# Start-up of the GNN gate pipeline: the first low-half subtraction moves to VectorE, and the first ScalarE and TensorE steps are reordered

A Trainium2 kernel in raw Bass, reviewed for correctness before it was run.

## The reference

~~~python
import numpy as np
import jax
import jax.numpy as jnp
def _softmax(x, axis=-1):
    return jax.nn.softmax(x, axis=axis)
def _gelu(x):
    return jax.nn.gelu(x, approximate=True)
def _silu(x):
    return jax.nn.silu(x)
def _sigmoid(x):
    return jax.nn.sigmoid(x)
def _layernorm(x, axis=-1, eps=1e-05):
    m = jnp.mean(x, axis=axis, keepdims=True)
    v = jnp.var(x, axis=axis, keepdims=True)
    return (x - m) / jnp.sqrt(v + eps)
def _scatter_add(tgt, idx, src, axis=0):
    return tgt.at[idx].add(src)
def _segment_sum(src, seg, n):
    return jax.ops.segment_sum(src, seg, n)
kernel_name = 'mk_gnn_ffn_d1_gnn_r8_6c62c5'
def setup_inputs(seed: int=0):
    np.random.seed(seed)
    _w = jnp.asarray
    def _rec_inputs():
        import jax
        import jax.numpy as jnp
        _gk = jax.random.key(seed)
        x = -6.415e-05 + 1 * jax.random.normal(jax.random.fold_in(_gk, 1), (1250, 1024), jnp.float32)
        src = jax.random.randint(jax.random.fold_in(_gk, 2), (20000,), 0, 1250, jnp.int32)
        dst = jnp.minimum((1250 * jax.random.uniform(jax.random.fold_in(_gk, 3), (20000,)) ** 2.0).astype(jnp.int32), 9999)
        _o = jnp.argsort(dst, stable=True)
        src = src[_o]
        dst = dst[_o]
        edge_type_8 = jax.random.randint(jax.random.fold_in(_gk, 12), (20000,), 0, 8, jnp.int32)
        return (x, src, dst, edge_type_8)
    x, src, dst, edge_type_8 = _rec_inputs()
    def _L0_gnn_setup():
        import jax, jax.numpy as jnp
        import numpy as np
        N, D, R, E = (1250, 1024, 8, 10000)
        def _rgcn(x, edge_index, edge_type, weight, root, bias):
            src, dst = (edge_index[0], edge_index[1])
            msgs = x[src]
            out = x @ root + bias
            n = x.shape[0]
            for r in range(weight.shape[0]):
                mask = (edge_type == r).astype(x.dtype)
                sums = jax.ops.segment_sum(msgs * mask[:, None], dst, num_segments=n)
                cnt = jax.ops.segment_sum(mask, dst, num_segments=n)
                mean = sums / jnp.maximum(cnt, 1.0)[:, None]
                out = out + mean @ weight[r]
            return out
        key = jax.random.key(seed)
        ks = jax.random.split(key, 8)
        s = 1.0 / np.sqrt(D)
        x = jax.random.normal(ks[0], (N, D), dtype=jnp.float32)
        edge_index = jax.random.randint(ks[1], (2, E), 0, N, dtype=jnp.int64)
        edge_type = jax.random.randint(ks[2], (E,), 0, R, dtype=jnp.int64)
        weight = jax.random.normal(ks[3], (R, D, D), dtype=jnp.float32) * s
        root = jax.random.normal(ks[4], (D, D), dtype=jnp.float32) * s
        bias = jnp.zeros((D,), dtype=jnp.float32)
        w_gate = jax.random.normal(ks[5], (2 * D, D), dtype=jnp.float32) * (1.0 / np.sqrt(2 * D))
        b_gate = jnp.zeros((D,), dtype=jnp.float32)
        return {'x': x, 'edge_index': edge_index, 'edge_type': edge_type, 'weight': weight, 'root': root, 'bias': bias, 'w_gate': w_gate, 'b_gate': b_gate}
    _L0_gnn_all = _L0_gnn_setup()
    _L0_gnn_in = {k: v for k, v in _L0_gnn_all.items() if k in ('weight', 'root', 'bias', 'w_gate', 'b_gate')}
    del _L0_gnn_all
    def _L0_ffn_setup():
        import jax, jax.numpy as jnp
        import numpy as np
        import math
        E = 16
        TOP_K = 2
        D = 1024
        F = 512
        SH = 256
        key = jax.random.key(seed)
        ks = jax.random.split(key, 10)
        s = lambda k, shape, fan: jax.random.normal(k, shape, jnp.float32) / np.sqrt(fan)
        return {'x': jax.random.normal(ks[0], (32, 256, D), jnp.float32), 'gate_w': s(ks[1], (E, D), D), 'up_w': s(ks[2], (E, F, D), D), 'up_b': s(ks[3], (E, F), D), 'gw': s(ks[4], (E, F, D), D), 'gb': s(ks[5], (E, F), D), 'down_w': s(ks[6], (E, D, F), F), 'down_b': s(ks[7], (E, D), F), 'sh_gate_w': s(ks[8], (SH, D), D), 'sh_up_w': s(ks[9], (SH, D), D), 'sh_down_w': s(jax.random.fold_in(key, 11), (D, SH), SH)}
    _L0_ffn_all = _L0_ffn_setup()
    _L0_ffn_in = {k: v for k, v in _L0_ffn_all.items() if k in ('gate_w', 'up_w', 'up_b', 'gw', 'gb', 'down_w', 'down_b', 'sh_gate_w', 'sh_up_w', 'sh_down_w')}
    del _L0_ffn_all
    return {'x': x, 'src': src, 'dst': dst, 'edge_type_8': edge_type_8, 'L0_gnn_weight': _L0_gnn_in['weight'], 'L0_gnn_root': _L0_gnn_in['root'], 'L0_gnn_bias': _L0_gnn_in['bias'], 'L0_gnn_w_gate': _L0_gnn_in['w_gate'], 'L0_gnn_b_gate': _L0_gnn_in['b_gate'], 'L0_ffn_gate_w': _L0_ffn_in['gate_w'], 'L0_ffn_up_w': _L0_ffn_in['up_w'], 'L0_ffn_up_b': _L0_ffn_in['up_b'], 'L0_ffn_gw': _L0_ffn_in['gw'], 'L0_ffn_gb': _L0_ffn_in['gb'], 'L0_ffn_down_w': _L0_ffn_in['down_w'], 'L0_ffn_down_b': _L0_ffn_in['down_b'], 'L0_ffn_sh_gate_w': _L0_ffn_in['sh_gate_w'], 'L0_ffn_sh_up_w': _L0_ffn_in['sh_up_w'], 'L0_ffn_sh_down_w': _L0_ffn_in['sh_down_w']}
def reference(x, src, dst, edge_type_8, L0_gnn_weight, L0_gnn_root, L0_gnn_bias, L0_gnn_w_gate, L0_gnn_b_gate, L0_ffn_gate_w, L0_ffn_up_w, L0_ffn_up_b, L0_ffn_gw, L0_ffn_gb, L0_ffn_down_w, L0_ffn_down_b, L0_ffn_sh_gate_w, L0_ffn_sh_up_w, L0_ffn_sh_down_w):
    import jax
    import jax.numpy as jnp
    def _L0_gnn_ref(x, edge_index, edge_type, weight, root, bias, w_gate, b_gate):
        import jax, jax.numpy as jnp
        import numpy as np
        N, D, R, E = (1250, 1024, 8, 10000)
        def _rgcn(x, edge_index, edge_type, weight, root, bias):
            src, dst = (edge_index[0], edge_index[1])
            msgs = x[src]
            out = x @ root + bias
            n = x.shape[0]
            for r in range(weight.shape[0]):
                mask = (edge_type == r).astype(x.dtype)
                sums = jax.ops.segment_sum(msgs * mask[:, None], dst, num_segments=n)
                cnt = jax.ops.segment_sum(mask, dst, num_segments=n)
                mean = sums / jnp.maximum(cnt, 1.0)[:, None]
                out = out + mean @ weight[r]
            return out
        u = _rgcn(x, edge_index, edge_type, weight, root, bias)
        z = jnp.concatenate([u, x], axis=1) @ w_gate + b_gate
        h = jnp.tanh(u) * z + x * (1.0 - z)
        return h
    def _L0_ffn_ref(x, gate_w, up_w, up_b, gw, gb, down_w, down_b, sh_gate_w, sh_up_w, sh_down_w):
        import jax, jax.numpy as jnp
        import numpy as np
        import math
        E = 16
        TOP_K = 2
        D = 1024
        F = 512
        SH = 256
        B, S, Dm = x.shape
        h = x.reshape(-1, Dm)
        T = h.shape[0]
        scores = jax.nn.sigmoid(h @ gate_w.T)
        cap = math.ceil(T / E * TOP_K)
        topk_score, topk_ids = jax.lax.top_k(scores.T, cap)
        xin = h[topk_ids]
        up = jnp.einsum('ecd,efd->ecf', xin, up_w) + up_b[:, None, :]
        g = jnp.einsum('ecd,efd->ecf', xin, gw) + gb[:, None, :]
        eo = jax.nn.silu(g) * up
        eo = jnp.einsum('ecf,edf->ecd', eo, down_w) + down_b[:, None, :]
        flat = (eo * topk_score[..., None]).reshape(-1, Dm)
        out = jnp.zeros_like(h).at[topk_ids.reshape(-1)].add(flat)
        out = out.reshape(B, S, Dm)
        shared = jax.nn.silu(jnp.einsum('bsd,fd->bsf', x, sh_gate_w)) * jnp.einsum('bsd,fd->bsf', x, sh_up_w)
        shared = jnp.einsum('bsf,df->bsd', shared, sh_down_w)
        return out + shared
    edge_index = jnp.stack([src, dst])
    x = x + _L0_gnn_ref(_layernorm(x, axis=-1), edge_index, edge_type_8, L0_gnn_weight, L0_gnn_root, L0_gnn_bias, L0_gnn_w_gate, L0_gnn_b_gate)
    x = x + _L0_ffn_ref(_layernorm(x, axis=-1)[None], L0_ffn_gate_w, L0_ffn_up_w, L0_ffn_up_b, L0_ffn_gw, L0_ffn_gb, L0_ffn_down_w, L0_ffn_down_b, L0_ffn_sh_gate_w, L0_ffn_sh_up_w, L0_ffn_sh_down_w)[0]
    return x
_drawn_inputs = setup_inputs
def setup_inputs(seed=0):
    import zlib
    import numpy as np
    out = dict(_drawn_inputs(seed))
    spreads = {'L0_gnn_bias': (0.0, 0.1), 'L0_gnn_b_gate': (0.0, 0.1)}
    factors = {'L0_ffn_up_b': 8.0, 'L0_ffn_gb': 7.76, 'L0_ffn_down_b': 3.391}
    for name, (base, spread) in spreads.items():
        noise = np.random.default_rng([zlib.crc32(name.encode()), seed]).standard_normal(out[name].shape)
        drawn = base * np.exp(spread * noise) if base else spread * noise
        out[name] = jnp.asarray(drawn.astype(out[name].dtype))
    for name, factor in factors.items():
        out[name] = (out[name] * factor).astype(out[name].dtype)
    return out
~~~

## The kernel before

This version passed the check below.

Parts that the change does not touch are left out, as marked.

~~~python
import concourse.bass as bass
from concourse import mybir
from contextlib import ExitStack
FP32 = mybir.dt.float32
FP16 = mybir.dt.float16
I32 = mybir.dt.int32
U32 = mybir.dt.uint32
ALU = mybir.AluOpType
ACT = mybir.ActivationFunctionType
AX_X = mybir.AxisListType.X
P = 128
N = 1250
D = 1024
NT = -(-N // P)
NP = NT * P
LAST = N - (NT - 1) * P
KD = D // P
HALF = D // 2
R = 8
E = 20000
EPART = 125
ECOL = E // EPART
GROUP = 2 * P
NG = (E + NT * (GROUP - 1)) // GROUP
ST = 2 * NG
NX = 16
F = 512
KF = F // P
SH = 256
KS = SH // P
CAP = -(-2 * N // NX)
REST = CAP - P
REST2 = 2 * REST
TOP8 = -(-CAP // 8)
EPS = 1e-5
WSC = 64.0
SSC = 1024.0
HALVES = 2 * (R + 3)
M_ROOT, M_GX, M_GU = 2 * R, 2 * R + 2, 2 * R + 4
CW = 2
CPH = KD // CW
COUNT_MAT = 3
TQ = NP // 5
TRIO = 80
SUNITS = KS * (NP // TQ)
MARK = -1.0e30
def build(nc, x, src, dst, etype, wall, bias, b_gate, gate_wT, upT, up_b, gT, gb, downT, down_b,
          sgT, suT, sdT, out):
    ctx = ExitStack()
    with ctx:
        FIXED = 196608
        MEM = ctx.enter_context(nc.sbuf_tensor("mem", [P, (FIXED + 16128) // 2], FP16))
# ... lines 53 to 67 left out
        XT, ZX, ACC, WB, WST, RING = 0, 40960, 81920, 122880, 155648, 163840
# ... lines 69 to 142 left out
        SLOTS = off
# ... lines 144 to 158 left out
        EST = ACC + 2 * 2 * 3 * 4096 * 2
# ... lines 160 to 173 left out
        A_LOW = CAP + REST
        a_t = at(XT + 31744, [2, 4, 160], FP32)
        eo = at(ZX, [2, 2, D], FP32)
        PT = [ctx.enter_context(nc.psum_tensor(f"pt{i}", [P, D], FP16))[:, :] for i in range(2)]
        PU = [ctx.enter_context(nc.psum_tensor(f"pu{i}", [P, 512], FP32))[:, :] for i in range(2)]
        PG = [[ctx.enter_context(nc.psum_tensor(f"pg{i}{j}", [P, 512], FP32))[:, :] for j in range(2)] for i in range(2)]
        y_tab = nc.dram_tensor("y_tab", [R * NP, 2 * D], FP16, kind="Internal").ap()
        rec_tab = nc.dram_tensor("rec_tab", [P * ST, 4], I32, kind="Internal").ap()
        rinv_tab = nc.dram_tensor("rinv_tab", [NP * R, 1], FP32, kind="Internal").ap()
        h_tab = nc.dram_tensor("h_tab", [NP, 2 * D], FP16, kind="Internal").ap()
        sem = lambda name: ctx.enter_context(nc.semaphore(name))
# ... lines 185 to 216 left out
        def wait(eng, s, value):
            if not isinstance(value, int) or value > 0:
                eng.wait_ge(s, value)
        def there(t):
            return not isinstance(t, int) or 0 <= t < NT
        def row(v, t):
            return v[:, t, :] if isinstance(t, int) else v[:, bass.ds(t, 1), :].rearrange("p a n -> p (a n)")
        def cols(v, first, n):
# ... lines 225 to 251 left out
        PR = [rest_rows(bank) for bank in PU]
# ... lines 253 to 255 left out
        def _(sp):
# ... lines 257 to 290 left out
            def sp_body(mat, store):
                for h in range(2):
                    m = mat * 2 + h
                    for qq in range(2):
                        for b in range(2):
# ... lines 296 to 299 left out
                            n = (m + 1) * CPH + q
                            if isinstance(n, int) and n + 2 >= HALVES * CPH:
                                continue
                            sp.wait_ge(w_hi, n + 1)
# ... lines 304 to 312 left out
            for t in range(NT):
                sp.dma_start(acc[:, t, :], bias.partition_broadcast(P)).then_inc(bias_in, 16)
            with sp.Fori(1, R) as mat:
                sp_body(mat, True)
# ... lines 317 to 327 left out
            def step(s, j, half):
                if there(s + 2):
                    t = s + 2
                    wait(sp, x1_set, s + 1)
                    sp.dma_start(xt2[:, j], x[t * P:(t + 1) * P, :] if isinstance(t, int) else x[bass.ds(t * P, P), :]
                                 ).then_inc(x2_in[j], 16)
                if there(s - 1):
                    t = s - 1
                    sp.wait_ge(h_hi, s)
# ... lines 337 to 361 left out
            def expert_chunks(e, par):
                for c in range(6):
                    if not (isinstance(e, int) and c < 4):
                        sp.wait_ge(est_hi, e * 6 + c)
                        sp.wait_ge(est_lo, e * 6 + c)
# ... lines 367 to 378 left out
        def _(pool):
# ... lines 380 to 397 left out
            own(g.memset(rec0, 0))
            g.memset(rec0[:, :, 1:2], -1).then_inc(rec0_set, 1)
            pool.wait_ge(rec0_set, 1)
            pool.dma_start(rec_tab.rearrange("(p t) f -> p (t f)", p=P),
                           rec0.rearrange("p t f -> p (t f)")).then_inc(rec0_out, 16)
            pool.wait_ge(rec0_out, 16)
            pool.wait_ge(pos_set, 1)
            for c in range(ECOL):
                pool.indirect_dma_start(rec_tab, bass.IndirectOffsetOnAxis(e_row[:, c:c + 1], 0),
                                        e_rec[:, c, :], None).then_inc(rec_out, 16)
            pool.wait_ge(rec_out, 16 * ECOL)
            pool.dma_start(rec.rearrange("p t f -> p (t f)"),
                           rec_tab.rearrange("(p t) f -> p (t f)", p=P)).then_inc(rec_in, 16)
            pool.wait_ge(rinv_set, 1)
            pool.dma_start(rinv_tab.rearrange("(d p r) f -> p d (r f)", d=NT, p=P),
                           rinv.rearrange("p (d r) -> p d r", r=R)).then_inc(rinv_out, 16)
            pool.wait_ge(rinv_out, 16)
            for T in range(ST):
                pool.indirect_dma_start(s_all[:, T:T + 1], None, rinv_tab,
                                        bass.IndirectOffsetOnAxis(rec[:, T, 3:4], 0)).then_inc(s_in, 16)
            pool.wait_ge(y_out[0], 16 * R * 2 * 5)
            pool.wait_ge(y_out[1], 16 * R * 2 * 5)
            pool.wait_ge(tables_used, 1)
            for T in range(ST):
                if T >= 8:
                    pool.wait_ge(grp_done, NG + (T - 8) // 2 + 1)
                pool.indirect_dma_start(ring[:, T % 8].rearrange("p a n -> p (a n)"), None, y_tab,
                                        bass.IndirectOffsetOnAxis(rec[:, T, 0:1], 0)).then_inc(row_in[T % 8], 16)
            pool.wait_ge(acc_all, 1)
            def step(s, j, half):
                if there(s + 2):
                    t = s + 2
                    pool.wait_ge(u_hi, s + 3)
                    g.tensor_tensor(out=up_pair[:, j, 1], in0=row(acc, t), in1=up_pair[:, j, 0],
                                    op=ALU.subtract).then_inc(u_lo, 1)
                if there(s + 1):
                    t = s + 1
                    pool.wait_ge(xn_set, s + (NT + 2))
                    g.tensor_tensor(out=xt2[:, 1 - j], in0=xt2[:, 1 - j], in1=xn2[:, 1 - j],
                                    op=ALU.add).then_inc(xx_set, 1)
                    pool.wait_ge(tanh_set, s + 2)
                    g.tensor_tensor(out=row(acc, t), in0=row(acc, t), in1=xn2[:, 1 - j],
                                    op=ALU.subtract).then_inc(d_set, 1)
                if there(s - 1):
                    t = s - 1
                    pool.wait_ge(h_hi, s)
                    g.tensor_tensor(out=h_pair[:, 1 - j, 1], in0=row(acc, t), in1=h_pair[:, 1 - j, 0],
                                    op=ALU.subtract).then_inc(h_lo, 1)
            steps(pool, step)
            def low(c):
                pool.wait_ge(est_hi, c + 4)
                w = ew[:, 0, :, c * 2048:(c + 1) * 2048]
                g.tensor_tensor(out=w[:, 1], in0=est[:, c % 2], in1=w[:, 0], op=ALU.subtract).then_inc(est_lo, 1)
            pool.wait_ge(db_hi, 1)
            g.tensor_tensor(out=db[32:32 + NX], in0=db32[32:32 + NX], in1=db[32:32 + NX], op=ALU.subtract).then_inc(db_lo, 1)
            pool.wait_ge(db_lo, 1)
            def shared_unit(i):
                pool.wait_ge(su_t, 3 * i + 3)
                pool.wait_ge(su_p, i + 1)
                t_ = s_t[:, i % 2]
                own(g.tensor_tensor(out=t_[:, 1], in0=t_[:, 0], in1=t_[:, 1], op=ALU.mult))
# ... lines 459 to 461 left out
                g.tensor_tensor(out=sact[:, 1, c, n * TQ:(n + 1) * TQ], in0=t_[:, 1],
                                in1=sact[:, 0, c, n * TQ:(n + 1) * TQ], op=ALU.subtract).then_inc(sa_lo, 1)
            for i in range(SUNITS):
                shared_unit(i)
# ... lines 466 to 501 left out
        def _(act):
            s = nc.scalar
            def split_n(n, ordinal, buf, q, b):
                act.wait_ge(wst_in[b], 16 * (ordinal + 1))
                ks = slice(q * CW, q * CW + CW) if isinstance(q, int) else bass.ds(q * CW, CW)
                s.activation(wb[:, buf, 0, ks, :], wst[:, b], ACT.Copy, scale=WSC).then_inc(w_hi, 1)
            def norm(t):
                if t % 2 == 0:
# ... lines 510 to 514 left out
                act.wait_ge(xn_set, t + 1)
                s.activation(xnp[:, t % 2, 0], xn32[:, t % 2], ACT.Copy).then_inc(xn_hi, 1)
            def evac_xT(t):
                act.wait_ge(xt_done, t + 1)
                s.activation(xT[:, 0, :, t * P:(t + 1) * P], PT[0].rearrange("p (k c) -> p k c", k=KD),
                             ACT.Copy).then_inc(xT_hi, 1)
            def evac_y(m, q, j):
                u = m * 10 + q * 2 + j
                act.wait_ge(unit_done, u + 1)
                wait(act, y_out[j], 16 * (m * 5 + q))
                s.activation(yst[:, j, 0], PU[j], ACT.Copy, scale=1.0 / WSC).then_inc(y_hi, 1)
            norm(0)
            for n in range(2):
# ... lines 528 to 534 left out
            for t in range(2, NT + 2):
# ... lines 536 to 539 left out
                if t + 1 < NT:
                    norm(t + 1)
                if t % 2 and u // 2 < CPH:
                    split_n(None, 2 + u // 4, 1, u // 2, u // 2 % 2)
            def rel_columns(Q, par):
                v_ = s_rel[:, Q * 8:Q * 8 + 8] if isinstance(Q, int) else s_rel[:, bass.ds(Q * 8, 8)]
                s.activation(rel8[:, par], v_, ACT.Copy).then_inc(rel8_set, 1)
            def scale_rows(Q, par, i):
                act.wait_ge(rel8_set, Q + 1)
                for st in range(2):
                    b = i * 2 + st
                    act.wait_ge(row_in[b], Q * 16 + 16)
                    for h in range(2):
                        act.wait_ge(row_set, Q * 16 + (b * 2 + h + 1))
                        s.activation(row_t[:, h], ring[:, b, 0, h * HALF:(h + 1) * HALF], ACT.Copy,
                                     scale=rel8[:, par, b:b + 1]).then_inc(row_scaled, 1)
            def body(mat, evac, halves=(0, 1)):
                for h in halves:
                    m = mat * 2 + h
                    def pair(q, qq, b):
# ... lines 560 to 562 left out
                        else:
                            Q = (m - 2 * R) * 5 + q
# ... lines 565 to 568 left out
                            act.wait_ge(unit_done, m * 10 + q * 2 + 1)
                        if b is not None and not (isinstance(m, int) and m + 1 >= HALVES):
                            split_n(None, (m + 1) * 2 + qq, (h + 1) % 2, q, b)
                        if not evac:
                            scale_rows(Q + 1, 1 - par, 0)
                            scale_rows(Q + 1, 1 - par, 1)
                    with act.Fori(0, 2) as qq:
                        for b in range(2):
                            pair(qq * 2 + b, qq, b)
                    pair(4, 2, None)
            body(0, True, (1,))
            with act.Fori(1, R) as mat:
                body(mat, True)
            act.wait_ge(tables_used, 1)
            rel_columns(0, 0)
            scale_rows(0, 0, 0)
            scale_rows(0, 0, 1)
            body(R, False)
            body(R + 1, False)
            for i in range(6):
                if i == 2:
                    rel_columns(21, 1)
                scale_rows(20 + (i + 2) // 4, (i + 2) // 4, (i + 2) % 4)
                if i == 0:
                    act.wait_ge(unit_done, M_GU * 10)
                if i % 2 == 0:
                    n = (HALVES - 1) * CPH + i // 2
                    split_n(n, n // 2, 1, i // 2, n % 2)
            split_n(n + 1, (n + 1) // 2, 1, CPH - 1, (n + 1) % 2)
            act.wait_ge(acc_all, 1)
            def step(s_, j, half):
                if there(s_ + 1):
                    act.wait_ge(tu_done, s_ + 2)
                    wait(act, mm_done, s_)
                    for a in range(2):
                        ins = s.activation(uT[:, 1 - j, a], PT[a].rearrange("p (k c) -> p k c", k=KD), ACT.Copy)
                    ins.then_inc(uT_set, 1)
                if there(s_ + 2):
                    wait(act, tu_done, s_ + 1)
                    s.activation(up_pair[:, j, 0], row(acc, s_ + 2), ACT.Copy).then_inc(u_hi, 1)
                if there(s_ + 1):
                    t = s_ + 1
                    act.wait_ge(x2_in[1 - j], (half + (j + 1)) * 16)
                    wait(act, xx_set, s_)
                    wait(act, d_set, s_)
                    s.activation(xn2[:, 1 - j], xt2[:, 1 - j], ACT.Identity, scale=col(rstd, t),
                                 bias=col(nmr, t)).then_inc(xn_set, 1)
                    act.wait_ge(u_lo, s_ + 2)
                    s.activation(row(acc, t), row(acc, t), ACT.Tanh).then_inc(tanh_set, 1)
                if there(s_ - 2):
                    act.wait_ge(th_done, s_ - 1)
                    for a in range(2):
                        ins = s.activation(cols(xT[:, a], (s_ - 2) * P, P), PT[a].rearrange("p (k c) -> p k c", k=KD),
                                           ACT.Copy)
                    ins.then_inc(hT_set, 1)
                if there(s_ - 1):
                    act.wait_ge(h_set, s_)
                    wait(act, th_done, s_ - 2)
                    wait(act, h_out[1 - j], (half + (j - 1)) * 16)
                    s.activation(h_pair[:, 1 - j, 0], row(acc, s_ - 1), ACT.Copy).then_inc(h_hi, 1)
            steps(act, step, -2, NT)
            act.wait_ge(mm_done, NT)
            act.wait_ge(sh_in, 48)
            for c in range(3):
                s.activation(sw[:, 0, c, :], sh_stage[:, c], ACT.Copy, scale=WSC).then_inc(est_hi, 1)
            steps(act, step, NT)
            def high(c):
                if c == 0:
                    act.wait_ge(est_lo, 3)
                act.wait_ge(est_in[c % 2], (c // 2 + 1) * 16)
                s.activation(est[:, c % 2], est[:, c % 2], ACT.Copy, scale=WSC).then_inc(est_sc, 1)
                act.wait_ge(est_sc, c + 1)
                s.activation(ew[:, 0, 0, c * 2048:(c + 1) * 2048], est[:, c % 2], ACT.Copy).then_inc(est_hi, 1)
            act.wait_ge(db_in, 16)
            s.activation(db32, db32, ACT.Copy, scale=WSC).then_inc(db_sc, 1)
            act.wait_ge(db_sc, 1)
            s.activation(db, db32, ACT.Copy).then_inc(db_hi, 1)
            act.wait_ge(sc_used, 1)
            s.activation(sc[:, 0:N], sc[:, 0:N], ACT.Tanh, scale=0.5).then_inc(tanh_sc, 1)
            act.wait_ge(tanh_sc, 1)
            s.activation(sc[:, 0:N], sc[:, 0:N], ACT.Identity, bias=1.0).then_inc(sig_set, 1)
            for i in range(SUNITS):
# ... lines 651 to 654 left out
                s.activation(t_[:, 0], g_[:, 0:TQ], ACT.Tanh, scale=0.5 / WSC).then_inc(su_t, 1)
                s.activation(t_[:, 1], g_[:, 0:TQ], ACT.Copy, scale=0.5 / WSC).then_inc(su_t, 1)
                s.activation(t_[:, 2], u_[:, 0:TQ], ACT.Copy, scale=1.0 / WSC).then_inc(su_t, 1)
                act.wait_ge(su_t, 3 * i + 1)
                s.activation(t_[:, 0], t_[:, 0], ACT.Identity, bias=1.0).then_inc(su_p, 1)
# ... lines 660 to 662 left out
                c, n = divmod(i, NP // TQ)
                s.activation(sact[:, 0, c, n * TQ:(n + 1) * TQ], t_[:, 1], ACT.Copy).then_inc(sa_hi, 1)
            act.wait_ge(sa_lo, SUNITS)
            for i in range(2 * NT):
                act.wait_ge(sd_done, i + 1)
                wait(act, sd_set, i - 1)
                s.activation(sd_b[:, i % 2], PU[i % 2], ACT.Copy, scale=1.0 / WSC).then_inc(sd_t, 1)
            act.wait_ge(top_set, 1)
            s.activation(top_f[:, 1, 0:CAP], top_v[0:NX, 0:CAP], ACT.Tanh, scale=0.5)
# ... lines 672 to 674 left out
            act.wait_ge(sd_set, 2 * NT)
            s.activation(smask, sc_work, ACT.Copy).then_inc(mask_hi, 1)
            def evac_xg(e, par, pr=PR):
                act.wait_ge(xgT_done, e + 1)
                s.activation(xgT[:, par, 0, :, 0:P], PT[0].rearrange("p (k c) -> p k c", k=KD), ACT.Copy)
                s.activation(xgT[:, par, 0, :, P:CAP], pr[0][:, :, 0:REST], ACT.Copy).then_inc(xgT_hi, 1)
            def expert(e, par, half, last):
                def gate_up(j):
# ... lines 683 to 690 left out
                def a_high(j):
                    act.wait_ge(a_set, e * 4 + (j + 1))
                    s.activation(a_pair[:, par, j, 0:CAP], a_t[:, j % 2, 3, 0:CAP], ACT.Copy).then_inc(a_hi, 1)
                def next_w(c):
                    if last:
# ... lines 696 to 698 left out
                    act.wait_ge(stage_in[(c + 2 * par) % 4], (half * 3 + ((c + 6 * par) // 4 + 1)) * 16)
                    s.activation(ew[:, 1 - par, 0, c * 2048:(c + 1) * 2048], stage[(c + 2 * par) % 4], ACT.Copy,
                                 scale=WSC).then_inc(est_hi, 1)
                s.activation(sco_e[:, par:par + 1], col(sco[:, 0], e), ACT.Copy).then_inc(sco_set, 1)
                for j in range(4):
                    gate_up(j)
# ... lines 705 to 710 left out
                for h in range(2):
                    next_w(3 + h)
                    act.wait_ge(dn_done, e * 4 + (h + 1))
                    wait(act, eo_out, e * 48 - 48)
                    s.activation(eo[:, par, 0, h * HALF:(h + 1) * HALF], PG[1][h], ACT.Copy,
                                 scale=sco_e[:, par:par + 1]).then_inc(dn_a, 1)
                next_w(5)
# ... lines 718 to 722 left out
        def _(pe):
            mm = nc.tensor.matmul
            def product(ps, lhs, rhs, ks, first=True, last=True):
                ks = range(ks) if isinstance(ks, int) else ks
                for i, k in enumerate(ks):
                    for a, b in ((0, 0), (0, 1), (1, 0)):
                        ins = mm(ps, lhs(a, k), rhs(b, k), start=first and i == 0 and (a, b) == (0, 0),
                                 stop=last and i == len(ks) - 1 and (a, b) == (1, 0))
                return ins
            def unit(m, h, q, j, between=None):
# ... lines 733 to 754 left out
            def sum_group(Q, i, base):
# ... lines 756 to 758 left out
                for h in range(2):
                    for s in range(2):
                        b = i * 2 + s
                        for c in range(2):
                            ins = mm(PG[i % 2][h], stile[:, b], ring[:, b, c, h * HALF:(h + 1) * HALF],
                                     start=s == 0 and c == 0, stop=s == 1 and c == 1)
                ins.then_inc(grp_done, 1)
            def body(mat, group=None, m0=0, halves=(0, 1)):
# ... lines 767 to 797 left out
                unit(0, 0, t // 2, t % 2)
            transpose_x(0)
            for t in range(1, NT):
                transpose_x(t)
                first_unit(t - 1)
            first_unit(NT - 1)
            pe.wait_ge(tot_set, 1)
            mm(PG[0][0][:, 0:NT], tri[0:EPART], tot16[0:EPART, 0:NT], start=True, stop=True)
            mm(PG[0][0][:, 16:16 + NT], ones16[0:EPART], tot16[0:EPART, 0:NT],
               start=True, stop=True).then_inc(prefix_done, 1)
            body(0, halves=(1,))
            with pe.Fori(1, COUNT_MAT) as mat:
                body(mat)
            with pe.Fori(COUNT_MAT, COUNT_MAT + 2) as mat:
                body(mat, count_group, COUNT_MAT * 2)
            tail(count_group)
            with pe.Fori(COUNT_MAT + 2, R) as mat:
                body(mat)
            body(R, sum_group, 2 * R)
            body(R + 1, sum_group, 2 * R)
            tail(sum_group)
            pe.wait_ge(acc_all, 1)
            pe.wait_ge(w_hi, HALVES * CPH)
            pe.wait_ge(w_lo, HALVES * CPH)
            def transpose_pair(pair):
                for a in range(2):
                    for k in range(KD):
                        ins = nc.tensor.transpose(PT[a][:, k * P:(k + 1) * P], pair[:, a, k * P:(k + 1) * P], ident)
                return ins
            def step(s, j, half):
                if there(s + 1):
                    pe.wait_ge(u_hi, s + 2)
                    pe.wait_ge(u_lo, s + 2)
                    wait(pe, hT_set, s - 2)
                    transpose_pair(up_pair[:, 1 - j]).then_inc(tu_done, 1)
                def gate_half(h):
                    if h == 0:
                        pe.wait_ge(uT_set, s + 1)
                        wait(pe, z_set, s - 1)
                    return product(PG[j][h], lambda a, k: uT[:, j, a, k, :], lambda b, k: wb[:, h, b, k, :], KD)
                if there(s):
                    gate_half(0)
                if there(s - 2):
                    pe.wait_ge(h_hi, s - 1)
                    pe.wait_ge(h_lo, s - 1)
                    if there(s + 1):
                        pe.wait_ge(uT_set, s + 2)
                    wait(pe, hT_set, s - 2)
                    transpose_pair(h_pair[:, j]).then_inc(th_done, 1)
                if there(s):
                    gate_half(1).then_inc(mm_done, 1)
                if there(s - 2):
                    pe.wait_ge(hT_set, s - 1)
                    wait(pe, sc_set, s - 2)
                    pe.wait_ge(gw_lo, 2)
                    product(PU[0][0:TRIO, 0:P], lambda a, k: gw[:, a, k, :],
                            lambda b, k: cols(xT[:, b, k, :], (s - 2) * P, P), KD).then_inc(sc_done, 1)
            steps(pe, step)
            pe.wait_ge(est_hi, 2)
            pe.wait_ge(est_lo, 2)
            pe.wait_ge(sc_set, NT)
            for i in range(SUNITS):
                c, n = divmod(i, NP // TQ)
                wait(pe, su_t, 3 * (i - 1))
                for w in range(2):
                    ins = product(PG[i % 2][w][:, 0:TQ], lambda a, k: sw[:, a, w, k * SH + c * P:k * SH + (c + 1) * P],
                                  lambda b, k: xT[:, b, k, n * TQ:(n + 1) * TQ], KD)
                ins.then_inc(su_done, 1)
            pe.wait_ge(est_hi, 3)
            pe.wait_ge(est_lo, 3)
            for i in range(2 * NT):
                t, h = divmod(i, 2)
                pe.wait_ge(sa_hi, SUNITS - NP // TQ + (t * P // TQ + 1))
# ... lines 871 to 945 left out
        def _(dve_):
# ... lines 947 to 959 left out
            def split(m1, buf, q, b, ordinal):
                dve_.wait_ge(w_hi, m1 * CPH + q + 1)
                ks = slice(q * CW, q * CW + CW) if isinstance(q, int) else bass.ds(q * CW, CW)
                v.scalar_tensor_tensor(out=wb[:, buf, 1, ks, :], in0=wst[:, b], scalar=WSC, in1=wb[:, buf, 0, ks, :],
                                       op0=ALU.mult, op1=ALU.subtract).then_inc(w_lo, 1)
            def x_stats(t):
                dve_.wait_ge(x_in[t], 16)
# ... lines 967 to 974 left out
            def norm_low(t):
                dve_.wait_ge(xn_hi, t + 1)
                wait(dve_, xt_done, t - 1)
                v.tensor_tensor(xnp[:, t % 2, 1], xn32[:, t % 2], xnp[:, t % 2, 0], ALU.subtract).then_inc(xn_lo, 1)
            def evac_xT(t):
                dve_.wait_ge(xt_done, t + 1)
                v.tensor_copy(xT[:, 1, :, t * P:(t + 1) * P],
                              PT[1].rearrange("p (k c) -> p k c", k=KD)).then_inc(xT_lo, 1)
            def evac_y(m, t, j):
                dve_.wait_ge(y_hi, m * 10 + t + 1)
                v.scalar_tensor_tensor(out=yst[:, j, 1], in0=PU[j], scalar=1.0 / WSC, in1=yst[:, j, 0],
                                       op0=ALU.mult, op1=ALU.subtract).then_inc(pu_free[j], 1)
            def edge_keys():
                dve_.wait_ge(edges_in, 48)
# ... lines 989 to 1005 left out
            def edge_offsets():
# ... lines 1007 to 1010 left out
                link(v.tensor_tensor_scan(tot[:, 1, :], ones10, tot[:, 0, :], 0.0, ALU.mult, ALU.add))
                link(v.tensor_tensor(tot[:, 2, :], tot[:, 1, :], tot[:, 0, :], ALU.subtract))
                link(v.scalar_tensor_tensor(out=tot[:, 3, :], in0=tot[:, 2, :], scalar=float(GROUP),
                                            in1=PG[0][0][:, 0:NT], op0=ALU.mult, op1=ALU.add))
# ... lines 1015 to 1039 left out
            def sum_tiles(Q, i):
                if not (isinstance(Q, int) and Q == 0):
                    dve_.wait_ge(grp_done, (Q - 1) * 4 + (NG + i + 1))
                for s in range(2):
                    T = Q * 8 + i * 2 + s
# ... lines 1045 to 1068 left out
            def sum_add(Q, i):
# ... lines 1070 to 1072 left out
                for h in range(2):
                    a = acc[:, bass.ds(d, 1), h * HALF:(h + 1) * HALF].rearrange("p a n -> p (a n)")
                    ins = v.scalar_tensor_tensor(out=a, in0=PG[i % 2][h], scalar=1.0 / SSC, in1=a, op0=ALU.mult, op1=ALU.add)
                ins.then_inc(pg_free[i % 2], 1)
            def half_row(x_, t, h):
                return row(x_, t)[:, h * HALF:(h + 1) * HALF]
            x_stats(0)
            x_stats(1)
# ... lines 1081 to 1095 left out
            for t in range(2, NT + 2):
# ... lines 1097 to 1100 left out
                if t + 1 < NT:
                    norm_low(t + 1)
                if t % 2 == 0 and t + 2 < NT:
                    x_rstd(t // 2 + 1)
                if t % 2 == 1 and t + 4 < NT:
                    x_stats(t + 3)
                    x_stats(t + 4)
                if t % 2 and u // 2 < CPH:
                    split(1, 1, u // 2, u // 2 % 2, None)
                if t == NT - 3:
# ... lines 1111 to 1113 left out
            for t in range(NT):
# ... lines 1115 to 1121 left out
                elif t == 4:
                    edge_groups()
                if t % 2 and t // 2 < CPH:
                    split(2, 0, t // 2, t // 2 % 2, None)
            dve_.wait_ge(small_in, 32)
            v.tensor_scalar(gbh, gb_s, 0.5, None, ALU.mult).then_inc(gw_lo, 1)
            def body(mat, kind, group=None, tiles=None, m0=0):
                for h in range(2):
                    m = mat * 2 + h
                    def unit(q, j):
# ... lines 1132 to 1134 left out
                        elif kind == "root":
                            dve_.wait_ge(unit_done, m * 10 + t + 1)
                            dve_.wait_ge(pg_free[0], ((m - m0) * 5 + q) * 2 + (NG // 2 + j + 2))
                            a = half_row(acc, t, h)
                            v.scalar_tensor_tensor(out=a, in0=PU[j], scalar=1.0 / WSC, in1=a,
                                                   op0=ALU.mult, op1=ALU.add).then_inc(pu_free[j], 1)
# ... lines 1141 to 1146 left out
                    def pair(q, qq, b):
                        for j in range(2):
                            def of_group(i):
                                Q = (m - m0) * 5 + q
# ... lines 1151 to 1159 left out
                            if group:
                                of_group(2 * j + 1)
                        if b is not None and not (isinstance(m, int) and m + 1 >= HALVES):
                            split(m + 1, (h + 1) % 2, q, b, None)
                    with dve_.Fori(0, 2) as qq:
# ... lines 1165 to 1167 left out
            def tail(group, tiles, beside=None):
                for Q in (20, 21):
                    for i in range(4):
                        rows = beside and (Q == 20 or i < 2)
                        if rows:
                            next_rows(Q, i, 0)
# ... lines 1174 to 1176 left out
                        if Q == 20:
                            tiles(21, i)
                        if beside and i % 2 == 0:
                            beside((Q - 20) * 2 + i // 2)
            with dve_.Fori(1, COUNT_MAT) as mat:
# ... lines 1182 to 1190 left out
                count_tiles(0, i)
            with dve_.Fori(COUNT_MAT, COUNT_MAT + 2) as mat:
                body(mat, "y", count_add, count_tiles, COUNT_MAT * 2)
            tail(count_add, count_tiles)
            dve_.wait_ge(pg_free[0], NG // 2 + 1)
            dve_.wait_ge(pg_free[1], NG // 2 + 1)
            link(v.tensor_scalar(cnt, cnt, 1.0, None, ALU.max))
            link(v.reciprocal(rinv, cnt))
            v.tensor_scalar(rinv, rinv, SSC, None, ALU.mult).then_inc(rinv_set, 1)
            with dve_.Fori(COUNT_MAT + 2, R) as mat:
                body(mat, "y")
            dve_.wait_ge(s_in, 16 * ST)
            link(v.tensor_copy(s_h16, s_all))
            link(v.reciprocal(s_rec, s_h16))
            link(v.tensor_tensor(s_rel, s_all, s_h16, ALU.subtract))
            link(v.tensor_tensor(s_rel, s_rel, s_rec, ALU.mult))
            v.memset(s_h16, 0.0).then_inc(tables_used, 1)
            dve_.wait_ge(bgate_in, 16)
            dve_.wait_ge(bias_in, 16 * NT)
            for i in range(4):
                sum_tiles(0, i)
            add_rows(0, 0)
            add_rows(0, 1)
            body(R, "root", sum_add, sum_tiles, 2 * R)
            body(R + 1, "gx", sum_add, sum_tiles, 2 * R)
            tail(sum_add, sum_tiles, lambda i: split(HALVES - 1, 1, i, i % 2, None))
            dve_.wait_ge(pg_free[0], NG + 1)
            dve_.wait_ge(pg_free[1], NG + 1)
            dve_.wait_ge(w_lo, HALVES * CPH)
            dve_.sem_inc(acc_all, 1)
            dve_.wait_ge(gw_in, 16)
            link(v.tensor_scalar(gw[:, 0], gw32, WSC, None, ALU.mult))
            v.scalar_tensor_tensor(out=gw[:, 1], in0=gw32, scalar=WSC, in1=gw[:, 0], op0=ALU.mult, op1=ALU.subtract).then_inc(gw_lo, 1)
            GATE_LINKS = 3 + 3 + 9 + 1
            def step(s, j, half):
                if there(s - 2):
                    dve_.wait_ge(sc_done, s - 1)
                    c = cols(sc, (s - 2) * P, P)
                    v.tensor_scalar(c, PU[0][0:TRIO, 0:P], 1.0 / WSC, 17.0, ALU.mult, ALU.min).then_inc(sc_set, 1)
                if there(s):
                    gate = chain(dve_, dve_gate, s * GATE_LINKS)
                    dve_.wait_ge(mm_done, s + 1)
                    for h in range(2):
                        zh = half_row(zx, s, h)
                        ins = v.scalar_tensor_tensor(out=zh, in0=PG[j][h], scalar=1.0 / WSC, in1=zh,
                                                     op0=ALU.mult, op1=ALU.add)
                    ins.then_inc(z_set, 1)
                    dve_.wait_ge(z_set, s + 1)
                    dve_.wait_ge(d_set, s + 1)
                    gate(v.tensor_tensor(row(acc, s), row(zx, s), row(acc, s), ALU.mult))
                    dve_.wait_ge(xx_set, s + 1)
                    v.tensor_tensor(row(zx, s), row(acc, s), xt2[:, j], ALU.add).then_inc(x1_set, 1)
                    dve_.wait_ge(x1_set, s + 1)
                    for h in range(2):
                        ins = v.bn_stats(stats[:, j, h, :], half_row(zx, s, h))
                    gate(ins)
                    gate(v.bn_aggr(mv2, stats[:, j].rearrange("p a b -> p (a b)")))
                    newton(gate, ln2[:, j, 0:1], nr2[:, 0:1], nr2[:, 1:2], mv2[:, 1:2])
                    gate(v.scalar_tensor_tensor(out=ln2[:, j, 1:2], in0=mv2[:, 0:1], scalar=-1.0, in1=ln2[:, j, 0:1],
                                                op0=ALU.mult, op1=ALU.mult))
                    v.tensor_scalar(row(acc, s), row(zx, s), ln2[:, j, 0:1], ln2[:, j, 1:2],
                                    ALU.mult, ALU.add).then_inc(h_set, 1)
                    assert gate.count[0] == GATE_LINKS
            steps(dve_, step, -2, NT + 1)
            for c in range(3):
                dve_.wait_ge(est_hi, c + 1)
                v.scalar_tensor_tensor(out=sw[:, 1, c, :], in0=sh_stage[:, c], scalar=WSC, in1=sw[:, 0, c, :],
                                       op0=ALU.mult, op1=ALU.subtract).then_inc(est_lo, 1)
            steps(dve_, step, NT + 1)
            dve_.wait_ge(sc_set, NT)
# ... lines 1261 to 1290 left out
            low = slice(64, 64 + NX)
            v.tensor_tensor(smask[low], sc_work[low], smask[low], ALU.subtract).then_inc(mask_lo, 1)
            dve_.wait_ge(sd_set, 2 * NT)
            def evac_xg(e, par, pr=PR):
# ... lines 1295 to 1304 left out
            def expert(e, par, half, last):
# ... lines 1306 to 1312 left out
                def a_low(j):
                    dve_.wait_ge(a_hi, e * 4 + (j + 1))
                    v.tensor_tensor(a_pair[:, par, j, CAP:A_LOW], a_t[:, j % 2, 3, P:CAP], a_pair[:, par, j, P:CAP],
                                    ALU.subtract)
                    v.tensor_tensor(a_pair[:, par, j, A_LOW:A_LOW + P], a_t[:, j % 2, 3, 0:P], a_pair[:, par, j, 0:P],
                                    ALU.subtract).then_inc(a_lo, 1)
                def next_w(c):
                    if last:
# ... lines 1321 to 1323 left out
                    v.scalar_tensor_tensor(out=w[:, 1], in0=stage[(c + 2 * par) % 4], scalar=WSC, in1=w[:, 0],
                                           op0=ALU.mult, op1=ALU.subtract).then_inc(est_lo, 1)
                for j in range(4):
                    product_of(j)
# ... lines 1328 to 1345 left out
def kernel(**inputs):
# ... lines 1347 to 1375 left out
    aps = {n: nc.dram_tensor("in_" + n, a.shape, mybir.dt.from_np(a.dtype), kind="ExternalInput").ap()
           for n, a in arrays.items()}
    out = nc.dram_tensor("out", (N, D), FP32, kind="ExternalOutput").ap()
# ... lines 1379 to 1382 left out
~~~

## The change

The change shortens the fill of the gate pipeline that starts once `acc_all` is raised. VectorE, idle at that moment, computes the low fp16 half of tile 0 in place of GpSimd, which then begins with tile 1. ScalarE makes the high half of tile 1 before it waits for the first transpose. TensorE runs the first gate half for tile 0 before it transposes tile 1, so matmuls start earlier; the steady-state steps stay as they were.

~~~diff
--- before.py
+++ after.py
@@ -424,9 +424,9 @@
                 pool.indirect_dma_start(ring[:, T % 8].rearrange("p a n -> p (a n)"), None, y_tab,
                                         bass.IndirectOffsetOnAxis(rec[:, T, 0:1], 0)).then_inc(row_in[T % 8], 16)
             pool.wait_ge(acc_all, 1)
             def step(s, j, half):
-                if there(s + 2):
+                if there(s + 2) and s > -2:
                     t = s + 2
                     pool.wait_ge(u_hi, s + 3)
                     g.tensor_tensor(out=up_pair[:, j, 1], in0=row(acc, t), in1=up_pair[:, j, 0],
                                     op=ALU.subtract).then_inc(u_lo, 1)
@@ -596,17 +596,21 @@
                     split_n(n, n // 2, 1, i // 2, n % 2)
             split_n(n + 1, (n + 1) // 2, 1, CPH - 1, (n + 1) % 2)
             act.wait_ge(acc_all, 1)
             def step(s_, j, half):
+                def u_high():
+                    wait(act, tu_done, s_ + 1)
+                    s.activation(up_pair[:, j, 0], row(acc, s_ + 2), ACT.Copy).then_inc(u_hi, 1)
+                if s_ == -1:
+                    u_high()
                 if there(s_ + 1):
                     act.wait_ge(tu_done, s_ + 2)
                     wait(act, mm_done, s_)
                     for a in range(2):
                         ins = s.activation(uT[:, 1 - j, a], PT[a].rearrange("p (k c) -> p k c", k=KD), ACT.Copy)
                     ins.then_inc(uT_set, 1)
-                if there(s_ + 2):
-                    wait(act, tu_done, s_ + 1)
-                    s.activation(up_pair[:, j, 0], row(acc, s_ + 2), ACT.Copy).then_inc(u_hi, 1)
+                if there(s_ + 2) and s_ != -1:
+                    u_high()
                 if there(s_ + 1):
                     t = s_ + 1
                     act.wait_ge(x2_in[1 - j], (half + (j + 1)) * 16)
                     wait(act, xx_set, s_)
@@ -824,20 +828,24 @@
                     for k in range(KD):
                         ins = nc.tensor.transpose(PT[a][:, k * P:(k + 1) * P], pair[:, a, k * P:(k + 1) * P], ident)
                 return ins
             def step(s, j, half):
-                if there(s + 1):
+                def transpose_u():
                     pe.wait_ge(u_hi, s + 2)
                     pe.wait_ge(u_lo, s + 2)
                     wait(pe, hT_set, s - 2)
                     transpose_pair(up_pair[:, 1 - j]).then_inc(tu_done, 1)
+                if there(s + 1) and s:
+                    transpose_u()
                 def gate_half(h):
                     if h == 0:
                         pe.wait_ge(uT_set, s + 1)
                         wait(pe, z_set, s - 1)
                     return product(PG[j][h], lambda a, k: uT[:, j, a, k, :], lambda b, k: wb[:, h, b, k, :], KD)
                 if there(s):
                     gate_half(0)
+                if s == 0:
+                    transpose_u()
                 if there(s - 2):
                     pe.wait_ge(h_hi, s - 1)
                     pe.wait_ge(h_lo, s - 1)
                     if there(s + 1):
@@ -1217,8 +1225,10 @@
             dve_.wait_ge(pg_free[0], NG + 1)
             dve_.wait_ge(pg_free[1], NG + 1)
             dve_.wait_ge(w_lo, HALVES * CPH)
             dve_.sem_inc(acc_all, 1)
+            dve_.wait_ge(u_hi, 1)
+            v.tensor_tensor(up_pair[:, 0, 1], acc[:, 0, :], up_pair[:, 0, 0], ALU.subtract).then_inc(u_lo, 1)
             dve_.wait_ge(gw_in, 16)
             link(v.tensor_scalar(gw[:, 0], gw32, WSC, None, ALU.mult))
             v.scalar_tensor_tensor(out=gw[:, 1], in0=gw32, scalar=WSC, in1=gw[:, 0], op0=ALU.mult, op1=ALU.subtract).then_inc(gw_lo, 1)
             GATE_LINKS = 3 + 3 + 9 + 1
~~~

## The check

The check is the build for the chip, then a run in the instruction-level simulator with its race detector on. The run must end, and the outputs must be finite and agree with the reference within bounds. The ways it can end:

A. it passes
B. a data race: two accesses to the same memory (SBUF, PSUM or DRAM) that nothing orders, a PSUM bank conflict among them
C. a semaphore race: a wait that different increments can meet, or an increment or clear that is not ordered with a wait and can change what the wait sees
D. deadlock or hang: instructions wait on each other for ever, whether the build finds the cycle, the simulator stops, or the run times out
E. NaN or inf turns up in an output or on the way
F. wrong values: finite, but they differ from the reference by more than the check allows
G. a read of memory that was never written or still holds another tile's data, or an access out of bounds
H. the build refuses the kernel: no space, an operand or instruction that the hardware rules do not allow, or a check of the builder such as low-precision accumulation
I. the chip stops the program with an error

## The review, before the run

Only the prologue, steps -2 to 0, should differ. The step functions also allow for a loop register as `s`. There `there()` is always true; -2, -1 and 0 are Python integers.

**`u_lo`, who increments it and who waits.** Before the change GpSimd made every increment, in tile order, so `u_lo >= n` meant that tiles 0 to n-1 were done. Now there are two producers:
- VectorE, tile 0: `dve_.wait_ge(u_hi, 1)`, then the subtraction into `up_pair[:, 0, 1]`, `.then_inc(u_lo, 1)`.
- GpSimd, tile 1 (s = -1): `pool.wait_ge(u_hi, s + 3)`, that is 2, then the subtraction into `up_pair[:, 1, 1]`, `.then_inc(u_lo, 1)`.

Something would have to put the first before the second. ScalarE raises `u_hi` to 1 at `s_ = -2`. At `s_ = -1` it now calls `u_high()` first, where `wait(act, tu_done, s_ + 1)` has value 0 and is skipped. So `u_hi` reaches 2 with no dependence on VectorE.

The old order ran `act.wait_ge(tu_done, s_ + 2)`, value 1, before that copy. `tu_done = 1` needed TensorE's transpose of tile 0, which needed `u_lo >= 1`. That chain would have kept GpSimd's increment behind VectorE's, and the reordering removes it. GpSimd at s = -2 now does nothing, so it adds no order either.

TensorE at s = -1 runs `pe.wait_ge(u_lo, s + 2)`, value 1, then `transpose_pair(up_pair[:, 1 - j])`, which reads `up_pair[:, 0, 1]`. GpSimd's tile 1 increment can satisfy this wait while VectorE is still writing tile 0's low half. ScalarE's `act.wait_ge(u_lo, s_ + 2)` at `s_ = -1`, which guards the in-place tanh of `acc[0]`, has the same weakness; its `tu_done` wait rests on TensorE's ambiguous wait.

On likely timing VectorE wins: it starts one ScalarE copy earlier, and the Trainium skill's "GPSIMD Engine Reference" puts GpSimd at about half VectorE's speed for two-input work. The numbers would probably be right, but nothing enforces the order. Elsewhere the code takes care of this: `est_lo` also has VectorE and GpSimd as producers, and `high(0)` first does `act.wait_ge(est_lo, 3)`.

**PT reuse at s = 0.** `u_hi >= 2` no longer implies that ScalarE has read PT. `gate_half(0)` now comes first and waits `uT_set >= 1`, so the transpose is ordered after the read. Safe.

**Steps from 1 on.** `u_hi >= s + 2` still follows the uT copies in ScalarE's order. Safe.

**Deadlock.** ScalarE at `s_ = 0` needs `tu_done >= 2`. TensorE gives it after `gate_half(0)` (`uT_set >= 1`, `u_hi >= 2`, `u_lo >= 2`), all produced earlier. VectorE waits for `u_hi >= 1` only after raising `acc_all`. No cycle.

**Counts.** `u_lo` still ends at NT: one from VectorE, nine from GpSimd. `u_hi`, `tu_done` and `uT_set` totals are unchanged.

**VectorE's read of `acc[:, 0, :]`.** It follows the waits on `pg_free` and `acc_all`, as ScalarE's read does. Safe.

**Later writes to `up_pair[:, 0]`.** They need `tu_done >= 1`; safe if tile 0's transpose is itself correctly ordered.

**Operands and numerics.** fp32 minus fp16 into fp16 on SBUF, the form already used in `norm_low`. Same arithmetic.

**Symbolic comparisons.** `s > -2`, `s == 0`, `s_ == -1` and the truth of `s` lack the `isinstance` guard used elsewhere. If comparisons on a loop register raise, the build stops; if they give truthy objects, steps run twice. This is a smaller doubt.

Least trust: the `u_lo >= 1` wait at TensorE's step -1, with two unordered increments from different engines.

Chances: A 9%, B 11%, C 67%, D 3%, E 1%, F 2%, G 1%, H 5%, I 1%.

Forecast: C.

## The result

The version failed with a semaphore race.

~~~text
SemaphoreRace: PE (I-13854) waits for semaphore $165 u_lo >= 1, which can be met by DVE (I-23909) (incremented it to 1) and also by Pool (I-2408) (incremented it to 2): on hardware the wait may pass after either.
~~~

## The repair

A later version passed the same check. Against the failing version:

~~~diff
--- before.py
+++ after.py
@@ -422,18 +422,20 @@
                 if T >= 8:
                     pool.wait_ge(grp_done, NG + (T - 8) // 2 + 1)
                 pool.indirect_dma_start(ring[:, T % 8].rearrange("p a n -> p (a n)"), None, y_tab,
                                         bass.IndirectOffsetOnAxis(rec[:, T, 0:1], 0)).then_inc(row_in[T % 8], 16)
             pool.wait_ge(acc_all, 1)
             def step(s, j, half):
                 if there(s + 2) and s > -2:
                     t = s + 2
                     pool.wait_ge(u_hi, s + 3)
+                    if s == -1:
+                        pool.wait_ge(u_lo, 1)
                     g.tensor_tensor(out=up_pair[:, j, 1], in0=row(acc, t), in1=up_pair[:, j, 0],
                                     op=ALU.subtract).then_inc(u_lo, 1)
                 if there(s + 1):
                     t = s + 1
                     pool.wait_ge(xn_set, s + (NT + 2))
                     g.tensor_tensor(out=xt2[:, 1 - j], in0=xt2[:, 1 - j], in1=xn2[:, 1 - j],
                                     op=ALU.add).then_inc(xx_set, 1)
                     pool.wait_ge(tanh_set, s + 2)
                     g.tensor_tensor(out=row(acc, t), in0=row(acc, t), in1=xn2[:, 1 - j],
~~~

## Why

The fault is one wait whose value two engines could supply. At step s = -1 TensorE runs `pe.wait_ge(u_lo, s + 2)`, which is `u_lo >= 1`, before transposing `up_pair[:, 0]`. It needs tile 0's low half, which after the change VectorE writes: `v.tensor_tensor(up_pair[:, 0, 1], acc[:, 0, :], up_pair[:, 0, 0], ALU.subtract).then_inc(u_lo, 1)`.

GpSimd also raises `u_lo`. The new `if there(s + 2) and s > -2:` makes it skip tile 0 and begin at s = -1 with tile 1. That subtraction waits only for `pool.wait_ge(u_hi, s + 3)`, value 2, and writes `up_pair[:, 1, 1]`.

Nothing put VectorE's increment first. ScalarE raises `u_hi` to 1 at `s_ = -2`. At `s_ = -1` it calls `u_high()` first; the wait inside, `wait(act, tu_done, s_ + 1)`, has value 0 and is skipped. So, once `acc_all` is raised, `u_hi` reaches 2 without any dependence on VectorE's subtraction, and both subtractions can be in flight together.

In the simulated run VectorE came first. The message says so: DVE "incremented it to 1" and Pool "incremented it to 2". The checker objects because the first of the two increments, whichever it is, meets `u_lo >= 1`.

It took two parts of the change together. With the former ScalarE order, `act.wait_ge(tu_done, s_ + 2)`, value 1, stood before the copy that makes `u_hi` 2. That wait needed TensorE's first transpose, which needed `u_lo >= 1`. At that time only VectorE could have supplied the 1. So moving the subtraction without moving `u_high()` forward would, by the code, have kept the order (not run). Before the change one engine made every increment, and the question did not arise.

TensorE's move of `transpose_u()` behind `gate_half(0)` at s = 0 plays no part. The wait that failed belongs to s = -1, where the `if there(s + 1) and s:` branch runs as before.

The repair adds, for s = -1 on GpSimd, `pool.wait_ge(u_lo, 1)` before the tile 1 subtraction. GpSimd has not incremented `u_lo` by then, so only VectorE can satisfy this wait. GpSimd's first increment therefore takes the value from 1 to 2, and `u_lo >= 1` means that tile 0 is done.

This is a cure and not a silencing, because it adds the missing order between the two producers. It closes no cycle: after VectorE itself raises `acc_all`, its increment waits only for `u_hi >= 1`, which ScalarE raises at `s_ = -2` without waiting for `u_lo`. The repaired version passed. Both added lines serve this purpose, and the move to VectorE and the reordering on ScalarE and TensorE were kept.

Later values need nothing more. GpSimd's tile 2 subtraction needs `u_hi >= 3`, which ScalarE raises at `s_ = 0` only after `tu_done >= 2`, and TensorE's second transpose follows `u_lo >= 2`. So only VectorE's increment and GpSimd's first can make up the 2.

ScalarE has a wait of the same value at `s_ = -1`, `act.wait_ge(u_lo, s_ + 2)`, before the in-place tanh of `acc[0]`. The message names only TensorE's. The evidence does not settle whether the checker would have objected to ScalarE's wait separately; the same repair orders it.

## On a chip

By the code, if GpSimd finished first, TensorE could transpose tile 0's low half before VectorE had written it, and ScalarE's tanh could overwrite `acc[0]` while VectorE still read it; the tool message says that "on hardware the wait may pass after either". VectorE may start one ScalarE copy earlier, and the Trainium skill's "GPSIMD Engine Reference" puts a two-input fp32 add on GpSimd at about twice VectorE's time, so the harmful order looks unlikely. No chip run is shown.

## The review in hindsight

The review was right in letter and in place. The deciding step was to list the producers of `u_lo` after the change and then ask what "would have to put the first before the second". It found that `tu_done` would have supplied that order and that calling `u_high()` first at `s_ = -1` took it away. It named TensorE's wait at step -1, the one in the message, and foresaw that VectorE would come first on likely timing, as it did in the simulated run. Its comparison with `est_lo`, where `high(0)` waits for 3 first, points to the same kind of wait as the repair added.

Its smaller doubt, that comparisons such as `s > -2` might raise or run steps twice, did not come about: the build succeeded, and the repaired version keeps those comparisons and passes.

## What to carry to other kernels

When part of a producer's work moves to another engine but both keep raising the same semaphore, ask of every wait on it which increments can reach the awaited value. Where unordered increments from different engines can each make up the awaited value, the count does not tell whose work is done. When a step is moved ahead of a wait, look for orders between other engines that the wait was supplying in passing. Here the meaning was restored by making the second producer wait for the first one's count before adding its own; with such a wait, check that no other increment can meet it and that it closes no cycle.
